# A change to a kernel

A Trainium2 kernel in raw Bass. Each change is traced through the code before it is run; then its result is given, and at the end why.

## The inputs

The reference program's inputs, by name, type and shape:

~~~text
x: float32 [3125, 256]
src: int32 [100000]
dst: int32 [100000]
L0_gnn_w_in: float32 [256, 256]
L0_gnn_b_in: float32 [256]
L0_gnn_ln1_g: float32 [2, 256]
L0_gnn_ln1_b: float32 [2, 256]
L0_gnn_ln2_g: float32 [2, 256]
L0_gnn_ln2_b: float32 [2, 256]
L0_gnn_wq: float32 [2, 256, 256]
L0_gnn_bq: float32 [2, 256]
L0_gnn_wk: float32 [2, 256, 256]
L0_gnn_bk: float32 [2, 256]
L0_gnn_wv: float32 [2, 256, 256]
L0_gnn_bv: float32 [2, 256]
L0_gnn_wo: float32 [2, 256, 256]
L0_gnn_bo: float32 [2, 256]
L0_gnn_w1: float32 [2, 256, 1024]
L0_gnn_b1: float32 [2, 1024]
L0_gnn_w2: float32 [2, 1024, 256]
L0_gnn_b2: float32 [2, 256]
L0_ffn_Wr: float32 [256, 8]
L0_ffn_br: float32 [8]
L0_ffn_W1: float32 [8, 256, 512]
L0_ffn_b1: float32 [8, 512]
L0_ffn_W2: float32 [8, 512, 256]
L0_ffn_b2: float32 [8, 256]
L0_ffn_gamma: float32 [256]
L0_ffn_beta: float32 [256]
~~~

## The kernel

This version passes the check below. Parts that the changes do not touch are left out, as marked.

~~~python
from contextlib import ExitStack
import concourse.bass as bass
from concourse import mybir
ALU = mybir.AluOpType
ACT = mybir.ActivationFunctionType
AX = mybir.AxisListType
F32 = mybir.dt.float32
BF16 = mybir.dt.bfloat16
I32 = mybir.dt.int32
U32 = mybir.dt.uint32
N, D, E = 3125, 256, 100000
H, DH = 8, 32
# ... lines 13 to 16 left out
P = 128
# ... lines 18 to 21 left out
QD = 4
# ... lines 23 to 25 left out
G = 8
NGRP = -(-NB // G)
# ... lines 28 to 42 left out
ROW = 2 * D
OWN = D - 2 * H
WOFF = D - H
MC = ROW - OWN
# ... lines 47 to 78 left out
        self.mid = kind == "mid"
# ... lines 80 to 104 left out
def program(nc, A, out):
    ctx = ExitStack()
    with ctx, nc.allow_non_contiguous_dma(reason="index tables and columns of vectors, once"):
# ... lines 108 to 117 left out
        kv_table = scratch("kv_table", [N, ROW])
        kv_table2 = scratch("kv_table2", [N, ROW])
        q_tab = scratch("q_tab", [QT * P, QC])
        agg_d = scratch("agg_d", [NB * P + NB, MC])
# ... lines 122 to 124 left out
        src_ix = sb("src_ix", [P, NB * QD], U32)
        pen5 = sb("pen5", [P, NB, QD + 1])
# ... lines 127 to 136 left out
        stage_ix = sb("stage_ix", [P, 2, G * QD], U32)
        hot_q = sb("hot_q", [P, 4, 2 * P])
        hot_w = sb("hot_w", [P, 4, P])
        s5 = sb("s5", [P, 2, G, H, QD + 1])
# ... lines 141 to 146 left out
        stage_o = sb("stage_o", [P, 4, MC])
# ... lines 148 to 167 left out
        kv_b = part(BT * ROW, TN).rearrange("p (j c) -> p j c", j=BT)
# ... lines 169 to 183 left out
        home = part(BT * MC, TN).rearrange("p (j c) -> p j c", j=BT)
# ... lines 185 to 197 left out
        l_first = part(2 * MC, HB).rearrange("p (a c) -> p a c", a=2)
        l_home = part(2 * MC, HB).rearrange("p (a c) -> p a c", a=2)
# ... lines 200 to 217 left out
        e_pack = part(2 * P * QD, HB).rearrange("p (a e j) -> p a e j", a=2, j=QD)
        e_move = part(2 * P * QD, HB).rearrange("p (a e j) -> p a e j", a=2, j=QD)
        e_next = o
        o = e_at
        e_valid = part(NB * QD)
        e_int = part(NB * QD).bitcast(U32)
# ... lines 224 to 244 left out
        pad_q = spare(2 * QD, PADQ // 2)
# ... lines 246 to 254 left out
        assert o <= QT * QC
        o = QT * QC
        zeros = spare(NB)
        n_tab = spare(12 * NT, TN).rearrange("p (a t) -> p a t", a=12)
        n_kbu = spare(NT, TN).bitcast(U32)
# ... lines 260 to 266 stand in the diff
        S = {n: sem(n) for n in (
            "sp_passed", "pool_passed", "dve_passed", "act_passed", "pe_passed", "pool_const", "dst_in", "src_in", "ends_in", "pads", "zeroed", "prep", "prep_pe", "cuts_made", "ql_out", "quads_out",
# ... lines 269 to 275 stand in the diff
        ONLY = {"x_late": ("last",), "kv_free": ("mid",), "q_done": ("mid",), "home": ("mid", "last"), "kvc": ("in", "mid"), "up": ("mid", "last", "moe"), "gelu": ("mid", "last", "moe")}
        PS = {k: {n: sem(f"{n}_{k}") for n in (
            "x_in", "x_late", "out_free", "head", "stat", "rs_ready", "rs_step", "dve", "tok", "turned", "evac", "mm", "bank_free", "up", "gelu", "kvc", "kv_free", "q_done", "done", "home")
            if k in ONLY.get(n, PASSES)} for k in PASSES}
        W_TOTAL = {"in": 10, "mid": 26, "last": 34}
# ... lines 281 to 284 left out
        def batches(eng, kind, one, between=None):
# ... lines 286 to 292 left out
                    one(it, False)
                one(NBATCH - 1, True)
        def pairs(eng, one):
            with eng.Fori(0, NBATCH // 2) as i:
                one(i * 2, False, 0)
# ... lines 298 to 304 stand in the diff
            step(0, 0, 0, 0, True, G, G, 0)
            with eng.Fori(0, PAIRS // 3) as i:
                for g in range(6):
                    step(i * 6 + (1 + g), (1 + g) % 2, i * 3 + (1 + g) // 2, i * 3 + (2 + g) // 2, False, G, G, (1 + g) % 3)
            step(NGRP - 3, 1, PAIRS, PAIRS + 1, False, G, G, (NGRP - 3) % 3)
# ... lines 310 to 312 left out
        vec, ten, sca, gps, syn = nc.vector, nc.tensor, nc.scalar, nc.gpsimd, nc.sync
        @block.sync
        def _(sp):
# ... lines 316 to 321 left out
            def positions(k, par, n):
                rows = rel_d.rearrange("b e -> (b e)").rearrange("(a w) -> a w", a=1)[:, bass.ds(k * (G * P), n * P)]
                sp.dma_start(pos_b[:, par, 0:n * P], rows.to_broadcast([P, n * P])).then_inc(S[f"pos_in{par}"], 16)
            def load_w(kind, layer):
                todo = []
                if kind == "in":
                    todo += [(w_sq[:, :, :], A["L0_gnn_w_in"].rearrange("(a p) n -> p a n", p=P)),
                             (bias_sq[:, :], A["L0_gnn_b_in"].rearrange("(a n) -> a n", a=1).to_broadcast([TN, D]))]
                else:
                    todo += [(w_sq[:, :, :], A["L0_gnn_wo"][layer].rearrange("(a p) n -> p a n", p=P)),
                             (bias_sq[:, :], A["L0_gnn_bo"][layer:layer + 1, :].to_broadcast([TN, D])),
                             (w_up[:, :, :], A["L0_gnn_w1"][layer].rearrange("(a p) n -> p a n", p=P)),
                             (up_bias[:, :], A["L0_gnn_b1"][layer].rearrange("(f p) -> p f", p=P)),
                             (w_down[:, :, :], A["L0_gnn_w2"][layer].rearrange("(f p) n -> p f n", p=P)),
                             (bias_down[:, :], A["L0_gnn_b2"][layer:layer + 1, :].to_broadcast([TN, D])),
                             (g_col[:, 2, :], A["L0_gnn_ln2_g"][layer].rearrange("(a p) -> p a", p=P)),
                             (g_col[:, 3, :], A["L0_gnn_ln2_b"][layer].rearrange("(a p) -> p a", p=P))]
                if kind in ("in", "mid"):
                    nl = 0 if kind == "in" else layer + 1
                    for i, n in enumerate("qkv"):
                        todo += [(w_qkv[:, :, i * D:(i + 1) * D], A[f"L0_gnn_w{n}"][nl].rearrange("(a p) n -> p a n", p=P)),
                                 (row_qkv[:, i * D:(i + 1) * D], A[f"L0_gnn_b{n}"][nl:nl + 1, :].to_broadcast([TN, D]))]
                    todo += [(g_col[:, 0, :], A["L0_gnn_ln1_g"][nl].rearrange("(a p) -> p a", p=P)),
                             (g_col[:, 1, :], A["L0_gnn_ln1_b"][nl].rearrange("(a p) -> p a", p=P))]
                for o_, i_ in todo:
                    sp.dma_start(o_, i_).then_inc(S["w_in_dma"], 16)
# ... lines 348 to 350 left out
            def dense(kind):
# ... lines 352 to 359 left out
                def load_v(it):
                    sp.dma_start(own_v[:, :, :], rows(kv_in, it, D, ROW)).then_inc(s["x_in"], 16)
                def first(it, last):
# ... lines 363 to 373 left out
                    if it == 4:
                        sp.wait_ge(S["pens_out"], 32)
                        for b in range(G):
                            n = len(range(b, NB, G))
                            rows_of = pens_d[b:b + (n - 1) * G + 1:G, :].rearrange("(a g) e -> a g e", a=1)
                            sp.dma_start(pens[LANES + b * H:LANES + (b + 1) * H, 0:n * P].rearrange("p (g e) -> p g e", e=P),
                                         rows_of.to_broadcast([H, n, P])).then_inc(S["pens_in"], 16)
                        for x in range(2):
                            positions(x, x, G)
# ... lines 383 to 400 left out
                if kind == "in":
                    load_x(0)
                    cuts()
                    batches(sp, kind, first)
# ... lines 405 to 411 left out
            def staggered(kind):
                s, no, o = PS[kind], PASS_NO[kind], Staggered(kind)
                def rows(t, it, c0=0, c1=None):
                    return t.rearrange("(t p) c -> p t c", p=TN)[:, bass.ds(it * BT, BT), c0:c1]
                def load_x(it):
                    sp.dma_start(x_in[:, :, :], rows(A["x"], it)).then_inc(s["x_late"], 16)
                def load_vh(it):
# ... lines 419 to 424 stand in the diff
                        if kind == "last":
                            hold(sp, s["stat"], o.norm1(it) * BT + BT, S["sp_passed"])
                            load_x(it + 1)
                    hold(sp, s["done"], it + 1, S["sp_passed"])
                    sp.dma_start(rows(h_dram, it), h_of[p]).then_inc(S["h_out"], 16)
# ... lines 430 to 457 left out
            def edges(layer):
                def put(b, i):
                    hold(sp, S["evac"], b + layer * NB + 1, S["sp_passed"])
                    sp.dma_start(agg_d[bass.ds(b * P, P), :], stage_o[:, i % 4, :]).then_inc(S[f"agg_out{i % 4}"], 16)
                def step(k, par, tk, tn, first, nk, nn, third):
                    if not first:
                        for i in range(G - 4, G):
                            put((k - 1) * G + i, i)
                    if nn == G:
                        hold(sp, S["near"], k * (2 * G) + (layer * NB + G) * 2, S["sp_passed"])
                        positions(k + 2, par, LASTG if tk is PAIRS else G)
                    for i in range(4):
                        put(k * G + i, i)
                in_groups(sp, step)
            load_w("in", 0)
# ... lines 473 to 494 stand in the diff
            sp.dma_start(row_qkv[0:1, 2 * D:3 * D], A["L0_ffn_beta"].rearrange("(a n) -> a n", a=1)).then_inc(S["gate_in"], 16)
            staggered("last")
            sp.wait_ge(S["chosen"], 1)
            f = FE // P
            chosen = []
# ... lines 500 to 504 left out
            for i, ex in enumerate(chosen):
                sp.dma_start(w_down[:, i * f:(i + 1) * f, :], A["L0_ffn_W2"].rearrange("x (f p) n -> p (x f) n", p=P)[:, bass.ds(ex * f, f), :]).then_inc(S["downs_in"], 16)
                sp.dma_start(b2_rows[:, i, :], A["L0_ffn_b2"][bass.ds(ex, 1), :].to_broadcast([TN, D])).then_inc(S["downs_in"], 16)
            dense("moe")
        @block.gpsimd
        def _(pool):
# ... lines 511 to 533 left out
            def dense(kind):
                s, n_norm = PS[kind], count(kind, "norm")
                def homes(it):
                    gps.tensor_copy(stage_h[:, :], home_ix[:, bass.ds(it * BT, BT)]).then_inc(S["ix_staged"], 1)
                    hold(pool, S["ix_staged"], it + {"mid": 1, "last": NBATCH + 1}[kind], S["pool_passed"])
# ... lines 539 to 561 left out
            def staggered(kind):
                s, o = PS[kind], Staggered(kind)
                def homes(it):
                    gps.tensor_copy(stage_h[:, :], home_ix[:, bass.ds(it * BT, BT)]).then_inc(S["ix_staged"], 1)
                    hold(pool, S["ix_staged"], it + {"mid": 1, "last": NBATCH + 1}[kind], S["pool_passed"])
# ... lines 567 to 586 left out
            def gathers(layer):
                def group(k, par, turn, n, begin):
                    hold(pool, S["ix_group"], k + (layer * NGRP + 1), S["pool_passed"])
                    for i in range(n):
                        if not begin:
                            hold(pool, S["agg"], (k - 2) * G + (layer * NB + i + 1), S["pool_passed"])
                        for j in range(QD):
                            gps.indirect_dma_start(out=chunk[:, par * G + i, j, :], out_offset=None, in_=table,
                                                   in_offset=bass.IndirectOffsetOnAxis(ap=stage_ix[:, par, i * QD + j:i * QD + j + 1], axis=0)).then_inc(gath[par * G + i], 16)
# ... lines 596 to 633 left out
        def _(pe):
# ... lines 635 to 639 left out
            def slots_of_cuts():
# ... lines 641 to 645 left out
                ten.matmul(bank[3][:, 0:NB], row127, e_cnt, start=True, stop=True).then_inc(S["prep_pe"], 1)
                ten.matmul(bank[3][:, NB:2 * NB], row0, e_cnt, start=True, stop=True).then_inc(S["prep_pe"], 1)
                ten.matmul(bank[2][:, NB:2 * NB], shift, e_cnt, start=True, stop=True).then_inc(S["prep_pe"], 1)
# ... lines 649 to 656 left out
            def rows_of_blocks():
                pe.wait_ge(S["prep"], PREP_ROWS)
                for n, x in enumerate((contn_row, e_t0, e_t1)):
                    for a in range(2):
                        mm = ten.transpose(bank[3][0:HB, (n * 2 + a) * H:(n * 2 + a + 1) * H], x[0:H, a * HB:(a + 1) * HB], ident[0:H, 0:H])
                for a in range(2):
                    mm = ten.transpose(bank[2][0:HB, a * P:(a + 1) * P], e_nrel[:, a * HB:(a + 1) * HB], ident[:, :])
                mm.then_inc(S["prep_pe"], 1)
            def packs_of_slots():
                pe.wait_ge(S["prep"], PREP_FULL)
                for j in range(QD):
                    for a in range(2):
                        mm = ten.transpose(bank[2 + j // 2][:, (j % 2 * 2 + a) * HB:(j % 2 * 2 + a + 1) * HB], e_pack[:, a, :, j], ident[0:HB, 0:HB])
                mm.then_inc(S["prep_pe"], 1)
            def fold(kind):
                pe.wait_ge(S["w_in_dma"], 16 * W_TOTAL[kind])
                mm = None
                if kind in ("in", "mid"):
                    for c0, c1, b in ((0, 512, bank[4]), (512, 768, bank[5])):
                        for a in range(2):
                            mm = ten.matmul(b[0:TN, 0:c1 - c0], g_col[:, 1, a:a + 1].to_broadcast([P, TN]), w_qkv[:, a, c0:c1], start=(a == 0), stop=(a == 1))
                if kind in ("mid", "last"):
                    for f in range(FFN // P):
                        for a in range(2):
                            mm = ten.matmul(bank[6][:, f:f + 1], w_up[:, a, f * P:(f + 1) * P], g_col[:, 3, a:a + 1], start=(a == 0), stop=(a == 1))
                mm.then_inc(S["w_pe"], 1)
            def dense(kind, between=None):
# ... lines 684 to 688 left out
                def batch(it, last):
                    turn = used = kvc = 0
                    for stage in PASSES[kind]:
                        if stage == "turn":
                            for j in range(BT):
                                pe.wait_ge(s["tok"], it * n_turn + turn + j + 1)
                                if j >= 2:
                                    pe.wait_ge(s["evac"], it * n_turn + turn + j - 1)
                                for a in range(2):
                                    mm = ten.transpose(bank[j % 2][:, a * TN:(a + 1) * TN], tok[:, j, a * P:(a + 1) * P], ident[0:TN, 0:TN])
                                mm.then_inc(s["turned"], 1)
                            turn += BT
                        elif stage == "proj":
                            for j in range(BT):
                                pe.wait_ge(s["evac"], it * n_turn + turn - BT + j + 1)
                                pe.wait_ge(s["bank_free"], it * n_used + used + FREE[j])
                                o_ = bank[4 + j % 3][0:TN, 0:D]
                                for a in range(2):
                                    mm = ten.matmul(o_, tok_T[:, a, j * TN:(j + 1) * TN], w_sq[:, a, :], start=(a == 0), stop=(a == 1))
                                mm.then_inc(s["mm"], 1)
                            used += BT
                        elif stage == "mlp":
                            pe.wait_ge(s["evac"], it * n_turn + turn)
                            for n in range(n_mlp):
# ... lines 713 to 715 left out
                                for a in range(2):
                                    mm = ten.matmul(bank[n % 4][:, 0:cn], w_up[:, a, f * P:(f + 1) * P], tok_T[:, a, c0:c0 + cn], start=(a == 0), stop=(a == 1))
                                mm.then_inc(s["up"], 1)
                            pe.wait_ge(s["gelu"], it * n_mlp + n_mlp)
                            for j in range(BT):
                                pe.wait_ge(s["bank_free"], it * n_used + used + FREE[j])
                                o_ = bank[4 + j % 3][0:TN, 0:D]
                                for f in range(FFN // P):
                                    mm = ten.matmul(o_, up_T[:, f, j * TN:(j + 1) * TN], w_down[:, f, :], start=(f == 0), stop=(f == FFN // P - 1))
                                mm.then_inc(s["mm"], 1)
                            used += BT
                        elif stage == "qkv":
                            if it == NBATCH - 1:
                                packs_of_slots()
                            for j in range(BT):
                                pe.wait_ge(s["evac"], it * n_turn + turn - BT + j + 1)
                                if j >= 2:
                                    pe.wait_ge(s["kvc"], it * BT + j - 1)
                                for c0, c1, b in ((0, 512, bank[4 + 2 * (j % 2)]), (512, 768, bank[5 + 2 * (j % 2)])):
                                    ten.matmul(b[0:TN, 0:c1 - c0], ones[0:1, 0:TN], row_qkv[0:1, c0:c1], start=True, stop=False)
                                    for a in range(2):
                                        mm = ten.matmul(b[0:TN, 0:c1 - c0], tok_T[:, a, j * TN:(j + 1) * TN], w_qkv[:, a, c0:c1], start=False, stop=(a == 1))
                                mm.then_inc(s["mm"], 1)
                batches(pe, kind, batch, between)
            def staggered(kind):
# ... lines 741 to 743 left out
                def turn(at):
                    for j in range(BT):
                        pe.wait_ge(s["tok"], at + j + 1)
                        if j >= 2:
                            pe.wait_ge(s["evac"], at + j - 1)
                        for a in range(2):
                            mm = ten.transpose(bank[j % 2][:, a * TN:(a + 1) * TN], tok[:, j, a * P:(a + 1) * P], ident[0:TN, 0:TN])
                        mm.then_inc(s["turned"], 1)
                def project(at, used):
                    for j in range(BT):
                        pe.wait_ge(s["evac"], at + j + 1)
                        pe.wait_ge(s["bank_free"], used + FREE[j])
                        for a in range(2):
                            mm = ten.matmul(bank[4 + j % 3][0:TN, 0:D], tok_T[:, a, j * TN:(j + 1) * TN], w_sq[:, a, :], start=(a == 0), stop=(a == 1))
                        mm.then_inc(s["mm"], 1)
                def batch(it, last, p):
                    turn(o.turn1(it))
                    pe.wait_ge(s["evac"], o.turn1(it) + BT)
                    for n in range(n_mlp):
# ... lines 763 to 765 left out
                        for a in range(2):
                            mm = ten.matmul(bank[n % 4][:, 0:cn], w_up[:, a, f * P:(f + 1) * P], tok_T[:, a, c0:c0 + cn], start=(a == 0), stop=(a == 1))
# ... lines 768 to 775 left out
                    for j in range(BT):
                        pe.wait_ge(s["bank_free"], o.free_mlp(it, last) + FREE[j])
                        for f in range(FFN // P):
                            mm = ten.matmul(bank[4 + j % 3][0:TN, 0:D], up_T[:, f, j * TN:(j + 1) * TN], w_down[:, f, :], start=(f == 0), stop=(f == FFN // P - 1))
                        mm.then_inc(s["mm"], 1)
                    if kind == "mid":
# ... lines 782 to 786 left out
                        for j in range(BT):
                            pe.wait_ge(s["evac"], o.turn2(it, last) + j + 1)
                            if j >= 2:
                                pe.wait_ge(s["kvc"], it * BT + j - 1)
                            for c0, c1, b in ((0, 512, bank[4 + 2 * (j % 2)]), (512, 768, bank[5 + 2 * (j % 2)])):
                                for a in range(2):
                                    mm = ten.matmul(b[0:TN, 0:c1 - c0], tok_T[:, a, j * TN:(j + 1) * TN], w_qkv[:, a, c0:c1], start=(a == 0), stop=(a == 1))
# ... lines 794 to 797 left out
            def edges(layer):
                g0, b0 = layer * NGRP, layer * NB
                def queries(third, i, t):
                    for a in range(2):
                        mm = ten.matmul(q_bank(third, i)[:, 0:QC], hot_q[:, i % 4, a * P:(a + 1) * P], qs[:, bass.ds(t * QC + a * QC, QC)],
                                        start=(a == 0), stop=(a == 1))
# ... lines 804 to 816 stand in the diff
                    if n == 1:
                        mm = ten.transpose(b_ch[0:nk * H, 0:P], top[:, 0:nk * H], ident[:, :])
                    else:
                        mm = ten.transpose(b_ch[:, P:P + nk * H], m_lane[0:nk * H, :], ident[0:nk * H, 0:nk * H])
# ... lines 821 to 833 stand in the diff
                    maxima(k, nk, 2)
                    if nn:
                        ahead(k + 1, third + 1, 0, nn, t)
                    if not first:
                        for i in range(G - 2, G):
                            sums(1 - par, third - 1, i, (k - 1) * G + (b0 + i))
                    for i in range(max(nn, G - 3)):
                        if 0 < i < nn:
                            ahead(k + 1, third + 1, i, nn, t)
# ... lines 843 to 853 stand in the diff
            def tiles_of(visit, n):
                _, t = nc.values_load_multi_w_load_instructions(
                    t_row[0:1, bass.ds(visit, n)], engines=[mybir.EngineType.PE], min_val=0, max_val=QT - 2,
                    skip_runtime_bounds_check_because="t_row counts the tiles that begin at or before a block's first node")
                return t
            def links(layer):
                pe.wait_ge(S["ends_kept"], (layer + 1) * NGRP * 2)
                for b in range(G):
                    mm = ten.matmul(bank[0][0:H, 0:2 * NGRP * G].rearrange("p (e g b) -> p e g b", e=2, b=G)[:, :, :, b],
# ... lines 863 to 865 left out
                for a in range(2):
                    for e in range(2):
                        mm = ten.transpose(bank[1][0:HB, (a * 2 + e) * H:(a * 2 + e + 1) * H], l_max[:, 2 + e, a * HB:(a + 1) * HB], ident[0:H, 0:H])
                mm.then_inc(S["l_pe"], 1)
                pe.wait_ge(S["l_dve"], layer * L_DVE + L_FIRST)
                for a in range(2):
                    for c in range(2):
                        mm = ten.matmul(bank[2 + a][0:HB, 0:MC], l_same[:, c, a * HB:(a + 1) * HB], l_first[:, c, :], start=(c == 0), stop=(c == 1))
# ... lines 874 to 895 left out
            for a in range(2):
                for b in range(NBATCH):
                    mm = ten.matmul(bank[5][:, a:a + 1], t_sum[:, b, a * P:(a + 1) * P], ones[0:TN, 0:1], start=(b == 0), stop=(b == NBATCH - 1))
# ... lines 899 to 901 left out
            for a in range(2):
                mm = ten.matmul(bank[6][0:1, 0:NEXP], small[:, a:a + 1], w_qkv[:, 0, a * NEXP:(a + 1) * NEXP], start=(a == 0), stop=(a == 1))
            mm.then_inc(S["route_pe"], 1)
            ten.matmul(bank[7][0:TN, :], ones[0:1, 0:TN], row_qkv[0:1, D:3 * D], start=True, stop=True).then_inc(S["route_pe"], 1)
            pe.wait_ge(S["route"], R_TOPW)
            ten.matmul(bank[4][:, 0:TOPK], ones[0:1, :], small[0:1, 62:64], start=True, stop=True).then_inc(S["route_pe"], 1)
            def experts():
# ... lines 909 to 911 left out
                def turn(it):
                    for j in range(BT):
                        pe.wait_ge(s["tok"], it * BT + j + 1)
                        if j >= 2:
                            pe.wait_ge(s["evac"], it * BT + j - 1)
                        for a in range(2):
                            mm = ten.transpose(bank[j % 2][:, a * TN:(a + 1) * TN], tok[:, j, a * P:(a + 1) * P], ident[0:TN, 0:TN])
                        mm.then_inc(s["turned"], 1)
                def batch(it, last):
                    pe.wait_ge(s["evac"], it * BT + BT)
                    pe.wait_ge(S["ups_in0"], 32)
                    for n in range(n_mlp):
# ... lines 924 to 928 left out
                        for a in range(2):
                            mm = ten.matmul(bank[n % 4][:, 0:cn], w_up[:, a, f * P:(f + 1) * P], tok_T[:, a, c0:c0 + cn], start=(a == 0), stop=(a == 1))
# ... lines 931 to 936 left out
                    for j in range(BT):
                        pe.wait_ge(s["bank_free"], it * BT + FREE[j])
                        for f in range(FFN // P):
                            mm = ten.matmul(bank[4 + j % 3][0:TN, 0:D], up_T[:, f, j * TN:(j + 1) * TN], w_down[:, f, :], start=(f == 0), stop=(f == FFN // P - 1))
# ... lines 941 to 945 left out
        def _(act):
            def dense(kind):
# ... lines 948 to 950 left out
                def batch(it, last):
                    turn = mm = 0
                    for stage in PASSES[kind]:
                        if stage == "turn":
                            for j in range(BT):
                                act.wait_ge(s["turned"], it * n_turn + turn + j + 1)
                                sca.activation(tok_T[:, :, j * TN:(j + 1) * TN], bank[j % 2][:, 0:2 * TN].rearrange("p (a n) -> p a n", a=2), ACT.Copy).then_inc(s["evac"], 1)
# ... lines 958 to 963 left out
                        elif stage == "qkv":
# ... lines 965 to 967 left out
                            for j in range(BT):
                                act.wait_ge(s["mm"], it * n_mm + mm + j + 1)
                                b0, b1 = bank[4 + 2 * (j % 2)], bank[5 + 2 * (j % 2)]
                                sca.activation(qf[:, j, 0:D], b0[0:TN, 0:D], ACT.Copy)
                                sca.activation(kv_b[:, j, 0:D], b0[0:TN, D:2 * D], ACT.Copy)
                                sca.activation(kv_b[:, j, D:ROW].rearrange("p (d h) -> p h d", h=H),
# ... lines 974 to 977 left out
            def staggered(kind):
                s, o = PS[kind], Staggered(kind)
                n_mlp = FFN // P * 2
                def turned(at):
                    for j in range(BT):
                        act.wait_ge(s["turned"], at + j + 1)
                        sca.activation(tok_T[:, :, j * TN:(j + 1) * TN], bank[j % 2][:, 0:2 * TN].rearrange("p (a n) -> p a n", a=2), ACT.Copy).then_inc(s["evac"], 1)
# ... lines 985 to 996 left out
            def edges(layer):
                g0, b0 = layer * NGRP, layer * NB
                def node_near(par, turn, i, n, fresh=False):
                    if not fresh:
# ... lines 1001 to 1003 left out
                    for a in range(2):
                        sca.activation(hot_q[:, i % 4, a * P:(a + 1) * P], pos_b[:, par, i * P:(i + 1) * P], ACT.Abs, bias=row_of[:, a:a + 1]).then_inc(S["near"], 1)
                def node_hot(i, n):
                    act.wait_ge(S["near"], n * 2 + 2)
                    sca.activation(hot_q[:, i % 4, :], hot_q[:, i % 4, :], ACT.Relu, bias=ones[:, 0:1], scale=-1.0).then_inc(S["hot_q"], 1)
                def copy_self(par, third, i, n):
                    act.wait_ge(S["q_ready"], n + 1)
                    sca.activation(s5[:, par, i, :, QD], q_bank(third, i)[:, D:QC], ACT.Copy).then_inc(S["self_copied"], 1)
                def place(b, i, n, fresh=False):
                    if not fresh:
                        hold(act, S["agg"], n - 3, S["act_passed"])
                    sca.activation(hot_w[:, i % 4, :], iota_f[:, 0:P], ACT.Abs, bias=nwpos[:, bass.ds(b, 1)]).then_inc(S["wpos_near"], 1)
                    act.wait_ge(S["wpos_near"], n + 1)
                    sca.activation(hot_w[:, i % 4, :], hot_w[:, i % 4, :], ACT.Relu, bias=ones[:, 0:1], scale=-1.0).then_inc(S["wpos"], 1)
                def evacuate(k, third, i, n, fresh=False):
                    if not fresh:
                        hold(act, S[f"agg_out{i % 4}"], k * (G // 4 * 16) + (layer * (NB // 4) + i // 4) * 16, S["act_passed"])
                    act.wait_ge(S["agg"], n + 1)
# ... lines 1022 to 1029 stand in the diff
                        else:
                            node_near(1 - par1, t1 + par1, i + 4 - G, n + 4)
                        node_hot(i + 4, n + 4)
                def indices(k, par, n):
                    sca.activation(stage_ix[:, par, 0:n * QD], src_ix[:, bass.ds(k * (G * QD), n * QD)], ACT.Copy).then_inc(S["ix_group"], 1)
                def step(k, par, tk, tn, first, nk, nn, third):
                    n = k * G + b0
                    virgin = first and layer == 0
                    if not first:
                        place((k - 1) * G + (G - 1), G - 1, n - 1)
                    act.wait_ge(S["chain"], (k + g0) * CHAIN + 5)
                    sca.activation(mtab[0:nk * H, :, bass.ds(k, 1)], m_lane[0:nk * H, ::P - 1].rearrange("p (e a) -> p e a", a=1), ACT.Copy).then_inc(S["ends_kept"], 1)
                    sca.activation(pen_now[:, :], pens[LANES:P, bass.ds((k + 1) * P if nn else 0, P + 1)], ACT.Copy).then_inc(S["ends_kept"], 1)
                    if not first:
                        evacuate(k - 1, third - 1, G - 4, n - 4)
                    if nn:
                        ahead(k + 1, 1 - par, tn, third + 1, 0, nn)
                    act.wait_ge(S["chain"], (k + g0) * CHAIN + 6)
                    mine = chunk[:, par * G:par * G + nk, :, :]
                    sca.activation(w_of[:, 0:nk], s5[:, par, 0:nk, :, 0:QD].rearrange("p b h j -> p b j h"), ACT.Exp).then_inc(S["weights"], 1)
                    sca.activation(mine[:, :, 0, OWN:WOFF], s5[:, par, 0:nk, :, QD], ACT.Exp).then_inc(S["weights"], 1)
                    if nn == G:
                        indices(k + 2, par, LASTG if tk is PAIRS else G)
                    place(k * G, 0, n, virgin)
                    if not first:
                        evacuate(k - 1, third - 1, G - 3, n - 3)
                        evacuate(k - 1, third - 1, G - 2, n - 2)
                    place(k * G + 1, 1, n + 1, virgin)
                    for i in range(max(nn, G - 3)):
                        if 0 < i < nn:
                            ahead(k + 1, 1 - par, tn, third + 1, i, nn)
                        if i < (G - 3 if nn else nk):
                            if i + 2 < nk:
                                place(k * G + (i + 2), i + 2, n + (i + 2), virgin and i < 2)
                            if i:
                                evacuate(k, third, i - 1, n + (i - 1), virgin and i - 1 < 4)
                            elif not first:
                                evacuate(k - 1, third - 1, G - 1, n - 1)
                    if not nn:
                        evacuate(k, third, nk - 1, n + nk - 1)
                act.wait_ge(S["pass_over"], layer + 1)
                for x in range(2):
                    indices(x, x, G)
# ... lines 1073 to 1079 stand in the diff
            def links(layer):
                act.wait_ge(S["l_dve"], layer * L_DVE + L_ARG)
                sca.activation(l_max[:, 2:4, :], l_max[:, 2:4, :], ACT.Exp).then_inc(S["l_act"], 1)
            dense("in")
            edges(0)
            links(0)
# ... lines 1086 to 1092 left out
            def experts():
                s = PS["moe"]
                n_mlp = FFN // P * 2
                def turned(it):
                    for j in range(BT):
                        act.wait_ge(s["turned"], it * BT + j + 1)
                        sca.activation(tok_T[:, :, j * TN:(j + 1) * TN], bank[j % 2][:, 0:2 * TN].rearrange("p (a n) -> p a n", a=2), ACT.Copy).then_inc(s["evac"], 1)
# ... lines 1100 to 1110 left out
        def _(v):
# ... lines 1112 to 1126 left out
            vec.tensor_copy(o_last, o_dst.rearrange("p (c j) -> p c j", j=QD)[:, :, QD - 1]).then_inc(S["cuts_made"], 1)
# ... lines 1128 to 1146 left out
            def rows_of_nodes(j):
# ... lines 1148 to 1150 left out
                elif j == 1:
                    do(tt(n_rowf, n_rowf, n_of.rearrange("p (t a) -> p t a", a=1).to_broadcast([TN, NT, P]), ALU.is_lt))
# ... lines 1153 to 1165 left out
            def slots_of_cuts():
# ... lines 1167 to 1184 left out
                st.did(tt(e_m, rows_at, e_run[:, :, 0:1].to_broadcast([HB, 2, P]), ALU.subtract))
                v.wait_ge(S["prep_pe"], 7)
                ts(e_quad_ix, bank[3][0:HB, 2 * P:4 * P].rearrange("p (a e) -> p a e", a=2)[:, :, 0], float(QD), None, ALU.mult).then_inc(S["slot_ix"], 1)
# ... lines 1188 to 1333 left out
            def dense(kind, between=None, aside=None):
# ... lines 1335 to 1361 left out
                def head(it, taken=False):
# ... lines 1363 to 1374 left out
                    else:
                        own, z = home[:, :, 0:H], home[:, :, H:2 * H]
                        val = home[:, :, 2 * H:MC].rearrange("p j (d h) -> p j d h", h=H)
# ... lines 1378 to 1384 left out
                        for j in range(BT):
                            tt(tok[:, j, :].rearrange("p (h d) -> p d h", h=H), own_v[:, j, :].rearrange("p (d h) -> p d h", h=H),
                               den[:, j:j + 1, :].to_broadcast([TN, DH, H]), ALU.mult).then_inc(s["tok"], 1)
                        st.did(bias(h_n[kind], bias_sq))
                    assert st.n == H_STEPS[kind], (kind, st.n)
                def batch(it, last):
# ... lines 1391 to 1393 left out
                    tiles = tokens_of(it) if kind in ("last", "moe") else None
                    stages = PASSES[kind][1:]
                    def next_head():
                        if not last:
                            v.wait_ge(s["evac"], it * n_tok + n_tok)
# ... lines 1399 to 1473 left out
            def staggered(kind):
                s, o = PS[kind], Staggered(kind)
                def bias(t, b):
                    return tt(t, t, b.rearrange("p (a c) -> p a c", a=1).to_broadcast([TN, BT, D]), ALU.add)
                def head(b):
# ... lines 1479 to 1482 left out
                    val = home[:, :, 2 * H:MC].rearrange("p j (d h) -> p j d h", h=H)
# ... lines 1484 to 1488 left out
                    hd.did(tt(mine, mine, own.rearrange("p j (a h) -> p j a h", a=1).to_broadcast([TN, BT, DH, H]), ALU.mult)); hd.sync(v)
                    hd.did(tt(mine, mine, val, ALU.add)); hd.sync(v)
                    for j in range(BT):
                        tt(tok[:, j, :].rearrange("p (h d) -> p d h", h=H), own_v[:, j, :].rearrange("p (d h) -> p d h", h=H),
                           den[:, j:j + 1, :].to_broadcast([TN, DH, H]), ALU.mult).then_inc(s["tok"], 1)
# ... lines 1494 to 1519 left out
                def batch(it, last, p):
# ... lines 1521 to 1527 left out
                    if not last:
                        v.wait_ge(s["evac"], o.turn1(it) + BT)
                        head(it + 1)
                        if kind == "last":
                            projected(it + 1, o.proj(it), o.free_proj(it), g, st)
                            rooted(o.norm1(it))
                            v.wait_ge(s["evac"], o.turn0(it) + BT)
# ... lines 1535 to 1553 left out
                    if not last:
                        v.wait_ge(s["evac"], o.turn0(it) + BT)
# ... lines 1556 to 1562 left out
                    for j in range(BT):
                        v.wait_ge(s["mm"], o.turn2(it, last) + j + 1)
                        b0, b1 = bank[4 + 2 * (j % 2)][0:TN], bank[5 + 2 * (j % 2)][0:TN]
                        st.did(tt(qf[:, j, 0:D], b0[:, 0:D], row_qkv[:, 0:D], ALU.add))
                        st.did(tt(kv_b[:, j, 0:D], b0[:, D:2 * D], row_qkv[:, D:2 * D], ALU.add))
                        tt(kv_b[:, j, D:ROW].rearrange("p (d h) -> p h d", h=H), b1[:, 0:D].rearrange("p (h d) -> p h d", h=H),
# ... lines 1569 to 1573 left out
                        if not last and j < 3:
                            if j == 0:
                                rooted(o.norm1(it))
                                v.wait_ge(s["evac"], o.turn2(it, last) + BT)
# ... lines 1578 to 1591 left out
                v.wait_ge(s["evac"], BT)
# ... lines 1593 to 1596 left out
            def edges(layer):
                g0, b0 = layer * NGRP, layer * NB
                def scores(par, i, turn, n, third):
                    s = par * G + i
                    v.wait_ge(gath[s], turn * (QD * 16) + (layer * uses(s) + 1) * QD * 16)
                    v.wait_ge(S["self_copied"], n + 1)
                    k_ = chunk[:, s, :, 0:D]
                    q = q_bank(third, i)[:, 0:D].rearrange("p (a w) -> p a w", a=1).to_broadcast([P, QD, D])
                    tt(k_, k_, q, ALU.mult).then_inc(S["q_used"], 1)
                def sum_scores(par, i, n):
# ... lines 1607 to 1624 stand in the diff
                    s = s5[:, par, 0:nk, :, :]
                    pen = pen5[:, bass.ds(k * G, nk), :]
                    v.wait_ge(S["score"], n + nk)
                    ch.did(tt(s[:, :, :, 0:QD], s[:, :, :, 0:QD], pen[:, :, 0:QD].rearrange("p b (a j) -> p b a j", a=1).to_broadcast([P, nk, H, QD]), ALU.add))
# ... lines 1629 to 1640 stand in the diff
                    ch.did(vec.tensor_tensor_scan(f_lane[lanes, :], pen_now[lanes, 0:P], b_ch[lanes, 0:P], -BIG, ALU.add, ALU.max))
# ... lines 1642 to 1652 stand in the diff
                    m = b_ch[:, P:P + nk * H].rearrange("p (b h a) -> p b h a", h=H, a=1).to_broadcast([P, nk, H, QD + 1])
# ... lines 1654 to 1660 stand in the diff
                        if i < (G - 3 if nn else nk):
# ... lines 1662 to 1672 stand in the diff
                in_groups(v, step)
                v.wait_ge(S["agg"], (layer + 1) * NB)
                v.wait_ge(S["evac"], (layer + 1) * NB)
                v.sem_inc(S["edges_over"], 1)
            def links(layer):
                ls = Steps(S["l_dve"], layer * L_DVE)
# ... lines 1679 to 1700 left out
                for e, x in enumerate((l_first, l_home)):
# ... lines 1702 to 1704 left out
                    ls.did(tt(x, x, l_ge[:, :, e, :].rearrange("p a (c h) -> p a c h", c=1).to_broadcast([HB, 2, MC // H, H]), ALU.mult))
# ... lines 1706 to 1708 left out
                for a in range(2):
                    ls.did(tt(l_home[:, a, :], l_home[:, a, :], bank[2 + a][0:HB, 0:MC], ALU.add))
# ... lines 1711 to 1792 left out
~~~

## The check

Each version is built for the chip and then run in the instruction-level simulator with its race detector on. The run must end, and the outputs must be finite and agree with the reference within bounds. A version can fail by a data race, a semaphore race, a deadlock, NaN or inf, wrong values, a read of memory that it has not written, or a refusal by the build. The simulator fills memory that was never written with NaN and refuses most reads of bytes that still belong to an earlier tile. The race detector takes semaphore waits and drains, with what follows from them, as order. Queue order serves between TensorE's matmuls and transposes, except in the row-tile case below; on another engine it does not order a compute instruction's write after an earlier compute instruction's read, whatever the distance. It also counts as data races, when nothing orders them, two engines on one PSUM bank and 32-partition quadrant, reads included; two matmuls from different row tiles of one tiling mode into one bank and quadrant; and two Pool instructions in which different Q7 cores both read or both write the same 16 partitions, the cores being counted from each operand's start partition. A wait on an engine's compute instruction covers its earlier compute instructions. Most reads of SBUF or PSUM bytes last written under another tensor's name are refused, padding included.

## Change 1, to the kernel above

~~~diff
--- before.py
+++ after.py
@@ -260,7 +260,7 @@
         assert o <= QSPACE, o
         z_pad = ring[0:29, at_late:at_late + 7 * QC]
         bank = [ctx.enter_context(nc.psum_tensor(f"bank{i}", [P, 512], F32)) for i in range(8)]
-        b_q, b_acc, b_two = (bank[0], bank[1]), bank[4:7], bank[7]
+        b_q, b_acc = (bank[0], bank[1], bank[6]), (bank[4], bank[5], bank[7])
         b_ch = bank[2]
         w_of = bank[3][:, 0:G * QD * H].rearrange("p (b j h) -> p b j h", b=G, j=QD)
         chunk = ring[:, :].rearrange("p (s j w) -> p s j w", s=SLOTS, j=QD)
@@ -269,7 +269,7 @@
             "rows_ix", "rows_in", "hots", "slot_ix", "quads_in", "pens_made", "pens_out", "pad_out",
             "w_in_dma", "w_pe", "w_dve", "w_step", "kv_out", "h_out", "q_out", "q_in", "out_done", "pass_over", "edges_over",
             "pens_in", "pos_in0", "pos_in1", "near", "hot_q", "q_ready", "q_used", "self_copied", "score",
-            "chain", "lanes", "ends_kept", "weights", "z_sum", "weighed", "w_ready", "wpos_near", "wpos", "agg", "evac", "agg_out0", "agg_out1", "agg_out2", "agg_out3", "ix_staged", "ix_group",
+            "chain", "lanes", "ends_kept", "weights", "z_sum", "w_ready", "wpos_near", "wpos", "agg", "evac", "agg_out0", "agg_out1", "agg_out2", "agg_out3", "ix_staged", "ix_group",
             "l_pe", "l_dve", "l_act", "l_in", "l_home", "l_put",
             "route", "gate_in", "ups_in0", "ups_in1", "downs_in", "route_pe", "route_act", "chosen")}
         gath = [sem(f"gath{s}") for s in range(SLOTS)]
@@ -298,7 +298,7 @@
                 one(i * 2 + 1, False, 1)
             one(NBATCH - 1, True, 0)
         def q_bank(third, i):
-            return b_q[(third * G + i) % 2]
+            return b_q[(third * G + i) % 3]
         def acc_bank(third, i):
             return b_acc[(third * G + i) % 3]
         def in_groups(eng, step):
@@ -419,6 +419,9 @@
                     sp.dma_start(own_v[:, :, :], rows(kv_in, it, D, ROW)).then_inc(s["x_in"], 16)
                     sp.dma_start(h_n[kind][:, :, :], rows(h_dram, it)).then_inc(s["x_in"], 16)
                 def batch(it, last, p):
+                    if last and kind == "mid":
+                        for x in range(2):
+                            positions(x, x, G)
                     if not last:
                         hold(sp, s["tok"], o.turn1(it) + 1, S["sp_passed"])
                         load_vh(it + 1)
@@ -473,22 +476,20 @@
             kv_out = kv_table
             dense("in")
             edges(0)
-            sp.wait_ge(S["edges_over"], 1)
-            for x in range(2):
-                positions(x, x, G)
-            load_w("mid", 0)
             kv_in, kv_out = kv_table, kv_table2
             def firsts(layer):
                 for i in range(4):
                     sp.wait_ge(S[f"agg_out{i}"], (layer + 1) * (NB // 4) * 16)
                 sp.dma_start(l_first, agg_d[0:NB * P, :].rearrange("(a b e) c -> b a e c", a=2, e=P)[:, :, P - 1, :]).then_inc(S["l_in"], 16)
+            sp.wait_ge(S["edges_over"], 1)
             firsts(0)
+            load_w("mid", 0)
             staggered("mid")
             kv_in = kv_table2
             edges(1)
             sp.wait_ge(S["edges_over"], 2)
+            firsts(1)
             load_w("last", 1)
-            firsts(1)
             sp.dma_start(w_qkv[:, 0, 0:2 * NEXP].rearrange("p (a n) -> p a n", a=2), A["L0_ffn_Wr"].rearrange("(a p) n -> p a n", p=P)).then_inc(S["gate_in"], 16)
             sp.dma_start(row_qkv[0:1, 0:NEXP], A["L0_ffn_br"].rearrange("(a n) -> a n", a=1)).then_inc(S["gate_in"], 16)
             sp.dma_start(row_qkv[0:1, D:2 * D], A["L0_ffn_gamma"].rearrange("(a n) -> a n", a=1)).then_inc(S["gate_in"], 16)
@@ -804,13 +805,13 @@
                     mm.then_inc(S["q_ready"], 1)
                 def sums(par, third, i, n, fresh=False):
                     s = par * G + i
-                    pe.wait_ge(S["w_ready"], n + 1)
+                    pe.wait_ge(S["w_ready"], n * 2 + 2)
                     pe.wait_ge(S["wpos"], n + 1)
                     if not fresh:
                         pe.wait_ge(S["evac"], n - 2)
-                    for j in range(QD // 2):
+                    for j in range(QD):
                         lo = OWN if j == 0 else D
-                        mm = ten.matmul(acc_bank(third, i)[:, lo - OWN:MC], hot_w[:, i % 4, :], chunk[:, s, j, lo:ROW], start=(j == 0), stop=(j == QD // 2 - 1), skip_group_check=True)
+                        mm = ten.matmul(acc_bank(third, i)[:, lo - OWN:MC], hot_w[:, i % 4, :], chunk[:, s, j, lo:ROW], start=(j == 0), stop=(j == QD - 1), skip_group_check=True)
                     mm.then_inc(S["agg"], 1)
                 def maxima(k, nk, n):
                     hold(pe, S["chain"], (k + g0) * CHAIN + (2 if n == 1 else 5), S["pe_passed"])
@@ -821,13 +822,13 @@
                     mm.then_inc(S["lanes"], 1)
                 def ahead(k1, third, i, nn, t):
                     n = k1 * G + (b0 + i)
-                    if nn == G or i + 2 < nn:
-                        pe.wait_ge(S["hot_q"], n + 3)
+                    if nn == G or i + 3 < nn:
+                        pe.wait_ge(S["hot_q"], n + 4)
                         hold(pe, S["q_used"], n + 1, S["pe_passed"])
-                        queries(third, i + 2, t[i])
+                        queries(third, i + 3, t[i])
                 def step(k, par, tk, tn, first, nk, nn, third):
                     if nn:
-                        t = tiles_of((k + 1) * G + 2, G if nn == G else nn - 2)
+                        t = tiles_of((k + 1) * G + 3, G if nn == G else nn - 3)
                     maxima(k, nk, 1)
                     if not first:
                         sums(1 - par, third - 1, G - 3, k * G + (b0 - 3))
@@ -843,11 +844,11 @@
                         if i < (G - 3 if nn else nk):
                             sums(par, third, i, k * G + (b0 + i), first and layer == 0 and i < 3)
                 pe.wait_ge(S["q_in"], (layer + 1) * (NBATCH + 1) * 16)
-                t = tiles_of(0, 2)
-                for x in range(2):
+                t = tiles_of(0, 3)
+                for x in range(3):
                     hold(pe, S["hot_q"], b0 + x + 1, S["pe_passed"])
                     queries(0, x, t[x])
-                t = tiles_of(2, G)
+                t = tiles_of(3, G)
                 for i in range(G):
                     ahead(0, 0, i, G, t)
                 in_groups(pe, step)
@@ -1022,8 +1023,8 @@
                     sca.activation(stage_o[:, i % 4, :], acc_bank(third, i)[:, 0:MC], ACT.Copy).then_inc(S["evac"], 1)
                 def ahead(k1, par1, t1, third, i, nn):
                     n = k1 * G + (b0 + i)
-                    if nn == G or i + 1 < nn:
-                        copy_self((par1 + (i + 1) // G) % 2, third + (i + 1) // G, (i + 1) % G, n + 1)
+                    if nn == G or i + 2 < nn:
+                        copy_self((par1 + (i + 2) // G) % 2, third + (i + 2) // G, (i + 2) % G, n + 2)
                     if nn == G or i + 4 < nn:
                         if i + 4 < G:
                             node_near(par1, t1, i + 4, n + 4)
@@ -1073,7 +1074,8 @@
                 for x in range(4):
                     node_near(0, 0, x, b0 + x, layer == 0)
                     node_hot(x, b0 + x)
-                copy_self(0, 0, 0, b0)
+                for x in range(2):
+                    copy_self(0, 0, x, b0 + x)
                 for i in range(G):
                     ahead(0, 0, 0, 0, i, G)
                 in_groups(act, step)
@@ -1607,18 +1609,10 @@
                     v.wait_ge(S["q_used"], n + 1)
                     vec.tensor_reduce(s5[:, par, i, :, 0:QD].rearrange("p h j -> p j h"),
                                       chunk[:, par * G + i, :, 0:D].rearrange("p j (h d) -> p j h d", h=H), AX.X, ALU.add).then_inc(S["score"], 1)
-                two = b_two[:, :].rearrange("p (j d h) -> p j d h", j=2, h=H)
-                def weigh(par, i, n, fresh=False):
-                    val = chunk[:, par * G + i, :, D:ROW].rearrange("p j (d h) -> p j d h", h=H)
-                    w = w_of[:, i].rearrange("p j (a h) -> p j a h", a=1)
-                    tt(val[:, 0:2], val[:, 0:2], w[:, 0:2].to_broadcast([P, 2, DH, H]), ALU.mult).then_inc(S["weighed"], 1)
-                    if not fresh:
-                        v.wait_ge(S["w_ready"], n)
-                    tt(two, val[:, 2:4], w[:, 2:4].to_broadcast([P, 2, DH, H]), ALU.mult).then_inc(S["weighed"], 1)
-                def halve(par, i, n):
-                    v.wait_ge(S["weighed"], n * 2 + 2)
-                    val = chunk[:, par * G + i, 0:2, D:ROW].rearrange("p j (d h) -> p j d h", h=H)
-                    tt(val, val, two, ALU.add).then_inc(S["w_ready"], 1)
+                def weigh(par, i, e):
+                    val = chunk[:, par * G + i, 2 * e:2 * e + 2, D:ROW].rearrange("p j (d h) -> p j d h", h=H)
+                    w = w_of[:, i, 2 * e:2 * e + 2].rearrange("p j (a h) -> p j a h", a=1)
+                    tt(val, val, w.to_broadcast([P, 2, DH, H]), ALU.mult).then_inc(S["w_ready"], 1)
                 def step(k, par, tk, tn, first, nk, nn, third):
                     n = k * G + b0
                     ch = Steps(S["chain"], (k + g0) * CHAIN)
@@ -1629,12 +1623,12 @@
                     ch.sync(v)
                     ch.did(vec.tensor_reduce(top[:, 0:nk * H].rearrange("p (b h) -> p b h", h=H), s, AX.X, ALU.max))
                     if not first:
-                        weigh(1 - par, G - 3, n - 3)
+                        weigh(1 - par, G - 3, 0)
                     ch.sync(v)
                     ch.did(tt(s[:, :, :, QD], s[:, :, :, QD], pen[:, :, QD:QD + 1].to_broadcast([P, nk, H]), ALU.add))
                     if not first:
-                        halve(1 - par, G - 3, n - 3)
-                        weigh(1 - par, G - 2, n - 2)
+                        weigh(1 - par, G - 3, 1)
+                        weigh(1 - par, G - 2, 0)
                     v.wait_ge(S["lanes"], (k + g0) * 2 + 1)
                     v.wait_ge(S["ends_kept"], (k + g0) * 2)
                     lanes = slice(0, nk * H)
@@ -1642,11 +1636,11 @@
                     ch.sync(v)
                     ch.did(vec.tensor_tensor_scan(m_lane[lanes, ::-1], pen_now[lanes, 1:P + 1][:, ::-1], f_lane[lanes, ::-1], -BIG, ALU.add, ALU.max))
                     if not first:
-                        halve(1 - par, G - 2, n - 2)
+                        weigh(1 - par, G - 2, 1)
                     if nn:
                         scores(1 - par, 0, tn, n + nk, third + 1)
                     if not first:
-                        weigh(1 - par, G - 1, n - 1)
+                        weigh(1 - par, G - 1, 0)
                     if nn:
                         sum_scores(1 - par, 0, n + nk)
                     v.wait_ge(S["lanes"], (k + g0) * 2 + 2)
@@ -1654,7 +1648,7 @@
                     ch.did(tt(s, s, m, ALU.subtract))
                     assert ch.n == CHAIN
                     if not first:
-                        halve(1 - par, G - 1, n - 1)
+                        weigh(1 - par, G - 1, 1)
                     for i in range(max(nn, G - 3)):
                         if i + 1 < nn:
                             scores(1 - par, i + 1, tn, n + (nk + i + 1), third + 1)
@@ -1662,11 +1656,11 @@
                             if i == 0:
                                 v.wait_ge(S["weights"], (k + g0) * 2 + 2)
                                 vec.tensor_reduce(chunk[:, par * G:par * G + nk, 0, WOFF:D], w_of[:, 0:nk].rearrange("p b j h -> p b h j"), AX.X, ALU.add).then_inc(S["z_sum"], 1)
-                            weigh(par, i, n + i, first and layer == 0 and i == 0)
+                            weigh(par, i, 0)
                         if i + 1 < nn:
                             sum_scores(1 - par, i + 1, n + (nk + i + 1))
                         if i < (G - 3 if nn else nk):
-                            halve(par, i, n + i)
+                            weigh(par, i, 1)
                 for i in range(G):
                     scores(0, i, 0, b0 + i, 0)
                     sum_scores(0, i, b0 + i)
~~~

### Trace

1. The hunks, in order.
- Banks: `b_q` becomes banks 0, 1, 6. `b_acc` becomes 4, 5, 7. `b_two` (bank 7) is dropped. `w_of` stays in bank 3, columns 0 to G*QD*H = 256.
- Semaphores: "weighed" is removed.
- `q_bank` takes the index modulo 3.
- SP, staggered: `positions(x, x, G)` moves into the last "mid" batch.
- SP, top level: `firsts` now stands before `load_w` for both layers.
- PE `sums`: waits `w_ready` at n*2+2 and runs QD = 4 matmuls instead of 2.
- PE `ahead`, `tiles_of`: look-ahead goes from 2 to 3 blocks.
- ACT `ahead` and prologue: `copy_self` runs 2 ahead instead of 1.
- DVE: `weigh`/`halve` through `two` become `weigh(par, i, e)`, e = 0 or 1, in place, one `w_ready` increment each. The calls in `step` are renamed one for one at the old positions.

2. Banks. With period 3, is the bank of one block the same from each caller? Block 10 is reached from the prologue as `queries(0, 10, ...)`, index 10, 10 % 3 = 1, so bank 1. In group 1 it is third = 1, i = 2, index 10, again bank 1. `third + 1` can be 3: 24 + i is i modulo 3, and group 3 has third 0, which agrees. `third - 1` = -1 gives -8 + i, which Python reduces to i + 1 modulo 3; third = 2 gives 16 + i, i + 1 modulo 3. These agree. The three accumulators are 4, 5, 7 and the queries 0, 1, 6, with chain and lanes in bank 2 and weights in bank 3: disjoint.

3. Query reuse. Block n+3 takes the bank of block n. PE's `ahead` holds `S["q_used"], n + 1`, which is DVE's multiply of block n, the last score read of that bank. The other reader is ACT's `copy_self` of block n. DVE's `scores` waits `S["self_copied"], n + 1` before that multiply, so the hold covers both readers. Closed.

4. Look-ahead order. ACT's prologue makes `node_hot` for x = 0..3, and `ahead(i)` makes block i+4. PE's `ahead(i)` needs `hot_q` at n+4, that is block i+3, made one ACT `ahead` earlier. The tile loads run (0, 3), then (3, G), then `(k + 1) * G + 3`, which are contiguous. The tail takes nn - 3 entries and is indexed only where i + 3 < nn. ACT's `copy_self` of i+2 waits `q_ready`, which PE issued one `ahead` before. No cycle shows.

5. The accumulation. j = 0 starts at OWN = 240 and covers 272 columns, carrying own weights, z and values; j = 1..3 write columns 16 to 272 with `start=False`. The `first_mm` matmul clears the whole bank's bits and covers every later column, so the sum is the old one without the pre-fold. Values j = 2, 3 are weighted in place by e = 1. Arithmetic agrees.

6. Count of `w_ready`. Blocks are weighed in order, two increments each, so block n has n*2+2 after its e = 1 call. PE's wait matches. `z_sum` is written earlier on DVE and ACT's own weights were awaited by `v.wait_ge(S["weights"], ...)`, so `sums` is ordered after them.

7. Removed block: who relied on it? `halve` read `two` and the chunk only; it did not read `w_of`. The old `weigh` held both reads of `w_of`. The new e = 1 half reads `w_of[:, i, 2:4]`, and it stands where `halve` stood. So each `halve` site is now a later read of `w_of`. Who overwrites `w_of`? ACT in `step`, for every group: `act.wait_ge(S["chain"], (k + g0) * CHAIN + 6)`, then `sca.activation(w_of[:, 0:nk], ..., ACT.Exp)`. `w_of` has a single copy, with no `par` index.

8. DVE chain by hand for step k = 1, layer 0. The `ch.did` calls are: add pen (1), reduce `top` (2), add pen at QD (3), forward scan (4), backward scan (5), `tt(s, s, m, ALU.subtract)` (6), then `assert ch.n == CHAIN`. So CHAIN is 6 and the sixth increment is the subtract. Group 0's tail blocks 5, 6, 7 are weighed in this step: `weigh(1 - par, G - 3, 0)`, `(G - 3, 1)`, `(G - 2, 0)`, `(G - 2, 1)`, `(G - 1, 0)`, all before the subtract. The last one, `weigh(1 - par, G - 1, 1)`, follows the subtract under `if not first`.
It reads `w_of[:, 7, 2:4]` for group 0. ACT, once chain reaches 12, writes `w_of[:, 0:8]` for group 1, which includes that block. The old code had `halve(1 - par, G - 1, ...)` here, with both `w_of` reads of block 7 before the sixth increment.

9. Is there another path from that `weigh` to ACT's Exp? Its only increment is `w_ready` = 16, awaited only by PE's `sums` of block 7. ACT would learn of that through `agg` at 8. ACT's instructions before the Exp in step 1: `place(7)` holds agg at n - 4 = 4; `ends_kept` waits chain + 5; `evacuate(G - 4)` waits agg at 5; `ahead(k + 1, i = 0)` waits `q_ready` of block 18.
PE issues that query and all of step 1's queries up to `ahead(..., 0, ...)` ahead of `sums(1 - par, third - 1, G - 1, ...)`: in the printed step, only `sums(G - 3)` comes before `maxima(k, nk, 2)`, and G-2, G-1 come after `ahead(k + 1, third + 1, 0, ...)`. So nothing PE signals by then depends on `w_ready` 16. The lines inside `node_near` are left out, but PE's queue cannot have reached `sums` of block 7 for that purpose. The first ACT wait covering it is `evacuate(k - 1, third - 1, G - 1, ...)`, after the Exp.

10. Consequence. DVE's read of bank 3, all partitions, and ACT's write of the same bytes are unordered. The Trainium skill's PSUM page says that ScalarE and VectorE on one bank and quadrant at once collide, even on disjoint columns. It happens in every middle group, in both layers. If ACT wins, block 7's j = 2, 3 also get the wrong weights.

11. Remaining places. `positions` in the last mid batch is issued once per x, and `pos_in` totals are unchanged; whether `pos_b` shares space is left out. `firsts` before `load_w` still follows the `agg_out` waits. `w_of[:, i, 2*e:2*e+2]` with one PSUM input to DVE is legal.

12. Weighing. The unordered pair of step 8 holds on every schedule from group 1 of layer 0 on, before any output, and the race detector counts it. No build fault or deadlock shows. The forecast is a data race on `w_of` in bank 3.

Verdict before the run: it fails with a data race (chance of passing: 4 in 100).

### Result

The version failed with a data race.

~~~text
PsumBankConflict: PSUM bank conflict (core 0): Activation WRITE(bank3) and the earlier DVE READ(bank3) both use PSUM bank 3, partitions 0-31, and nothing orders them: the earlier instruction is DVE instruction #512 and engine Activation is only synchronized with DVE instructions through #511.
Prior Instruction I-18027 : DVE TensorTensor out=[dt.float32@ring_set+15616:[[32768, 128], [512, 2], [1, 256]]] in=[dt.float32@ring_set+15616:[[32768, 128], [512, 2], [1, 256]], dt.float32@bank3_set+240:[[512, 128], [8, 2], [0, 32], [1, 8]]] op=AluOpType.mult  update:S[w_ready]++1
Current Instruction I-12107 : ACT Activation wait:S[chain]>=R[Activation_tmp_12104] out=[dt.float32@bank3_set:[[512, 128], [1, 256]]] in=[dt.float32@s5_set+320:[[640, 128], [40, 8], [1, 4], [5, 8]], 0, 1, 0] func=ActivationFunctionType.Exp  update:S[weights]++1
~~~

## Trying a fix

Steps 8 to 10 found this: DVE instruction #512, updating w_ready and reading bank3_set+240, is `weigh(1 - par, G - 1, 1)`; Activation I-12107's chain wait reaches only #511, the subtract. The repair must put that read before the sixth chain increment, where both old reads stood.

~~~diff
--- before.py
+++ after.py
@@ -1644,10 +1644,10 @@
                     if nn:
                         sum_scores(1 - par, 0, n + nk)
+                    if not first:
+                        weigh(1 - par, G - 1, 1)
                     v.wait_ge(S["lanes"], (k + g0) * 2 + 2)
                     m = b_ch[:, P:P + nk * H].rearrange("p (b h a) -> p b h a", h=H, a=1).to_broadcast([P, nk, H, QD + 1])
                     ch.did(tt(s, s, m, ALU.subtract))
                     assert ch.n == CHAIN
-                    if not first:
-                        weigh(1 - par, G - 1, 1)
                     for i in range(max(nn, G - 3)):
                         if i + 1 < nn:
~~~

Every `weigh` of the previous group now precedes the subtract, so the chain wait before the Exp covers all reads of `w_of`. The moved call waits on nothing, and `w_ready` keeps its order and totals, so neither a deadlock nor a wrong count follows. The other `weigh` calls already precede the next group's sixth increment. What remains is a fault the first one hid, above all the earlier `positions`, since the placing of `pos_b` is left out. Chance of passing: 84 in 100.

The patched version passed the check.

The run confirms the cause and the cure: the read now comes before the sixth chain increment. The patched version was not run on a chip. The patch gives up `weigh(1 - par, G - 1, 1)` overlapping ACT's work after that increment, since ACT's Exp now waits for this read too. Directly before the subtract, after the `lanes` wait, would also do. Nor must the read be moved, as the try says: a wait in ACT for `w_ready` of at least `n * 2` before the Exp would order the same pair (not run). The try also calls the `positions` calls earlier; the change issues them later, in the last "mid" batch. No hunk was tested alone.

## Why change 1 failed

The rule comes from the check and the Trainium skill's PSUM page: two engines on one bank and quadrant need an order between them. Before the change, `weigh(1 - par, G - 1, n - 1)` made both `w_of` reads ahead of the subtract, so ACT's chain wait covered them. A chip could be harmed too (not run): that page reports PSUM_COLLISION and wrong data for colliding readers.

The trace in hindsight. The forecast was right. Steps 7 and 8 decided it: step 7 saw that the `halve` sites had become reads of `w_of`, and step 8 placed one of them after the sixth chain increment. Step 9 closed the other path, through `agg`.

The patched version keeps the three-bank queries, the `w_ready` counts, four matmuls in `sums` and the earlier `firsts`, so its pass agrees with what steps 2 to 6 found, and step 11 on `firsts`. Step 11 left open, over left-out lines, whether `pos_b` shares space; the patched version keeps the `positions` move and passed.

To carry over. When a step is replaced by one that reads a tile the old step did not read, check each old call site against every wait that lets another engine write that tile or, if the tile is in PSUM, read or write its bank and quadrant.
